# A change to a kernel

A Trainium2 kernel in raw Bass. Each change is traced through the code before it is run; then its result is given, and at the end why.

## The reference

~~~python
import numpy as np
import jax
import jax.numpy as jnp
def _softmax(x, axis=-1):
    return jax.nn.softmax(x, axis=axis)
def _gelu(x):
    return jax.nn.gelu(x, approximate=True)
def _silu(x):
    return jax.nn.silu(x)
def _sigmoid(x):
    return jax.nn.sigmoid(x)
def _layernorm(x, axis=-1, eps=1e-05):
    m = jnp.mean(x, axis=axis, keepdims=True)
    v = jnp.var(x, axis=axis, keepdims=True)
    return (x - m) / jnp.sqrt(v + eps)
def _scatter_add(tgt, idx, src, axis=0):
    return tgt.at[idx].add(src)
def _segment_sum(src, seg, n):
    return jax.ops.segment_sum(src, seg, n)
kernel_name = 'mk_macaron_d1_jaxref_r8_aa1f4d'
def setup_inputs(seed: int=0):
    np.random.seed(seed)
    _w = jnp.asarray
    def _L0_attn_setup():
        import jax, jax.numpy as jnp
        import numpy as np
        D_MODEL = 256
        N_HEADS = 32
        HEAD_DIM = D_MODEL // N_HEADS
        B, T = (4, 512)
        def _reference_tuple_inner(x, W_in, W_out, log_A, W_dt, b_dt):
            Bsz, Tlen, D = x.shape
            H, hd = log_A.shape
            xp = jnp.einsum('btd,ed->bte', x, W_in)
            dt = jax.nn.softplus(jnp.einsum('btd,hd->bth', xp, W_dt) + b_dt)
            A_cont = -jnp.exp(log_A)
            a = jnp.exp(dt[..., None] * A_cont)
            xh = xp.reshape(Bsz, Tlen, H, hd)
            def combine(c1, c2):
                a1, u1 = c1
                a2, u2 = c2
                return (a1 * a2, a2 * u1 + u2)
            _, ys = jax.lax.associative_scan(combine, (a, xh), axis=1)
            s = ys[:, -1]
            y = jnp.einsum('btd,ed->bte', ys.reshape(Bsz, Tlen, D), W_out)
            return (y, s)
        key = jax.random.key(seed)
        ks = jax.random.split(key, 6)
        return {'x': jax.random.normal(ks[0], (B, T, D_MODEL), dtype=jnp.float32), 'W_in': jax.random.normal(ks[1], (D_MODEL, D_MODEL), dtype=jnp.float32) * (1.0 / np.sqrt(D_MODEL)), 'W_out': jax.random.normal(ks[2], (D_MODEL, D_MODEL), dtype=jnp.float32) * (1.0 / np.sqrt(D_MODEL)), 'log_A': jax.random.normal(ks[3], (N_HEADS, HEAD_DIM), dtype=jnp.float32) * 0.02, 'W_dt': jax.random.normal(ks[4], (N_HEADS, D_MODEL), dtype=jnp.float32) * (1.0 / np.sqrt(D_MODEL)), 'b_dt': jax.random.normal(ks[5], (N_HEADS,), dtype=jnp.float32) * 0.02}
    _L0_attn_in = _L0_attn_setup()
    def _L0_ffn_setup():
        import jax, jax.numpy as jnp
        import numpy as np
        TOP_K = 4
        key = jax.random.key(seed)
        ks = jax.random.split(key, 9)
        B, T, D, H, NE = (2, 128, 256, 176, 16)
        s = 0.02
        return {'x': jax.random.normal(ks[0], (B, T, D), jnp.float32), 'gate_w': jax.random.normal(ks[1], (NE, D), jnp.float32) * s, 'gate_b': jax.random.normal(ks[2], (NE,), jnp.float32) * s, 'w1_shared': jax.random.normal(ks[3], (D, H), jnp.float32) * s, 'w2_shared': jax.random.normal(ks[4], (H, D), jnp.float32) * s, 'w3_shared': jax.random.normal(ks[5], (D, H), jnp.float32) * s, 'w1_routed': jax.random.normal(ks[6], (NE, D, H), jnp.float32) * s, 'w2_routed': jax.random.normal(ks[7], (NE, H, D), jnp.float32) * s, 'w3_routed': jax.random.normal(ks[8], (NE, D, H), jnp.float32) * s}
    _L0_ffn_in = _L0_ffn_setup()
    _d = {'L0_attn_x': _L0_attn_in['x'], 'L0_attn_W_in': _L0_attn_in['W_in'], 'L0_attn_W_out': _L0_attn_in['W_out'], 'L0_attn_log_A': _L0_attn_in['log_A'], 'L0_attn_W_dt': _L0_attn_in['W_dt'], 'L0_attn_b_dt': _L0_attn_in['b_dt'], 'L0_ffn_gate_w': _L0_ffn_in['gate_w'], 'L0_ffn_gate_b': _L0_ffn_in['gate_b'], 'L0_ffn_w1_shared': _L0_ffn_in['w1_shared'], 'L0_ffn_w2_shared': _L0_ffn_in['w2_shared'], 'L0_ffn_w3_shared': _L0_ffn_in['w3_shared'], 'L0_ffn_w1_routed': _L0_ffn_in['w1_routed'], 'L0_ffn_w2_routed': _L0_ffn_in['w2_routed'], 'L0_ffn_w3_routed': _L0_ffn_in['w3_routed']}
    _x0 = _d['L0_attn_x']
    _d['L0_attn_x'] = jax.random.normal(jax.random.fold_in(jax.random.key(seed), 1), (4, 512, 256), dtype=_x0.dtype)
    del _x0
    return _d
def reference(L0_attn_x, L0_attn_W_in, L0_attn_W_out, L0_attn_log_A, L0_attn_W_dt, L0_attn_b_dt, L0_ffn_gate_w, L0_ffn_gate_b, L0_ffn_w1_shared, L0_ffn_w2_shared, L0_ffn_w3_shared, L0_ffn_w1_routed, L0_ffn_w2_routed, L0_ffn_w3_routed):
    def _L0_attn_ref(x, W_in, W_out, log_A, W_dt, b_dt):
        import jax, jax.numpy as jnp
        import numpy as np
        D_MODEL = 256
        N_HEADS = 32
        HEAD_DIM = D_MODEL // N_HEADS
        B, T = (4, 512)
        def _reference_tuple_inner(x, W_in, W_out, log_A, W_dt, b_dt):
            Bsz, Tlen, D = x.shape
            H, hd = log_A.shape
            xp = jnp.einsum('btd,ed->bte', x, W_in)
            dt = jax.nn.softplus(jnp.einsum('btd,hd->bth', xp, W_dt) + b_dt)
            A_cont = -jnp.exp(log_A)
            a = jnp.exp(dt[..., None] * A_cont)
            xh = xp.reshape(Bsz, Tlen, H, hd)
            def combine(c1, c2):
                a1, u1 = c1
                a2, u2 = c2
                return (a1 * a2, a2 * u1 + u2)
            _, ys = jax.lax.associative_scan(combine, (a, xh), axis=1)
            s = ys[:, -1]
            y = jnp.einsum('btd,ed->bte', ys.reshape(Bsz, Tlen, D), W_out)
            return (y, s)
        return _reference_tuple_inner(x, W_in, W_out, log_A, W_dt, b_dt)[0]
    def _L0_ffn_ref(x, gate_w, gate_b, w1_shared, w2_shared, w3_shared, w1_routed, w2_routed, w3_routed):
        import jax, jax.numpy as jnp
        import numpy as np
        TOP_K = 4
        n_experts = w1_routed.shape[0]
        logits = jnp.einsum('ed,btd->bte', gate_w, x)
        scores = jax.nn.sigmoid(logits) + gate_b
        weights, indices = jax.lax.top_k(scores, TOP_K)
        weights = weights / weights.sum(-1, keepdims=True)
        shared_out = jax.nn.silu(x @ w1_shared) * (x @ w3_shared) @ w2_shared
        one_hot = jax.nn.one_hot(indices, n_experts, dtype=x.dtype)
        router_probs = (weights[..., None] * one_hot).sum(-2)
        h1 = jnp.einsum('btd,edc->btec', x, w1_routed)
        h2 = jnp.einsum('btd,edc->btec', x, w3_routed)
        h3 = jax.nn.silu(h1 * h2)
        experts_out = jnp.einsum('btec,ecd->bted', h3, w2_routed)
        routed_out = jnp.einsum('bted,bte->btd', experts_out, router_probs)
        return shared_out + routed_out
    x = L0_attn_x
    x = x + 0.5 * _L0_ffn_ref(_layernorm(x, axis=-1), L0_ffn_gate_w, L0_ffn_gate_b, L0_ffn_w1_shared, L0_ffn_w2_shared, L0_ffn_w3_shared, L0_ffn_w1_routed, L0_ffn_w2_routed, L0_ffn_w3_routed)
    x = x + _L0_attn_ref(_layernorm(x, axis=-1), L0_attn_W_in, L0_attn_W_out, L0_attn_log_A, L0_attn_W_dt, L0_attn_b_dt)
    x = x + 0.5 * _L0_ffn_ref(_layernorm(x, axis=-1), L0_ffn_gate_w, L0_ffn_gate_b, L0_ffn_w1_shared, L0_ffn_w2_shared, L0_ffn_w3_shared, L0_ffn_w1_routed, L0_ffn_w2_routed, L0_ffn_w3_routed)
    return x
_drawn_inputs = setup_inputs
def setup_inputs(seed=0):
    import zlib
    import numpy as np
    out = dict(_drawn_inputs(seed))
    spreads = {}
    factors = {'L0_attn_log_A': 8.0,
     'L0_attn_b_dt': 8.0,
     'L0_ffn_gate_w': 8.0,
     'L0_ffn_gate_b': 8.0,
     'L0_ffn_w1_shared': 6.333,
     'L0_ffn_w2_shared': 6.248,
     'L0_ffn_w3_shared': 6.244,
     'L0_ffn_w1_routed': 8.0,
     'L0_ffn_w2_routed': 8.0,
     'L0_ffn_w3_routed': 8.0}
    for name, (base, spread) in spreads.items():
        noise = np.random.default_rng([zlib.crc32(name.encode()), seed]).standard_normal(out[name].shape)
        drawn = base * np.exp(spread * noise) if base else spread * noise
        out[name] = jnp.asarray(drawn.astype(out[name].dtype))
    for name, factor in factors.items():
        out[name] = (out[name] * factor).astype(out[name].dtype)
    return out
~~~

## The kernel

This version passes the check below. Parts that the changes do not touch are left out, as marked.

~~~python
import concourse.bass as bass
from concourse import mybir
from contextlib import ExitStack
import numpy as np
B, T, D = 4, 512, 256
H = 176
NE, TOPK = 16, 4
HEADS = 32
P = 128
N = B * T
NT = N // P
DC = D // P
# ... lines 13 to 15 left out
NSLOT_MAX = (N * TOPK + NE * (P - 1)) // P
UN = 4
NS = NSLOT_MAX
NT_TE = -(-NS // UN) * UN
STEPS = NT + NS
LAG_X, LAG_H, LAG_T, LAG_Y = 0, 1, 2, 4
PE_UN = 2 * UN
NHD, NHA = 4, 2
PHASE_HIGHS = {9: (4, 0), 11: (4, 1), 13: (5, 0), 14: (5, 1)}
DVE_UP = (0, 1, 15)
# ... lines 26 to 36 stand in the diff
CHAIN_HIGHS = {2: (6, 7, 8, 9), 5: (10,), 8: (11,)}
PICK_HIGHS = {1: 12, 4: 13, 7: 14, 9: 15}
# ... lines 39 to 41 left out
EPS = 1e-5
# ... lines 43 to 45 left out
WE = W13 + W2C
GS = 2 * H + NE
WSH = DC * GS + W2C
MT = 2
CHUNKS = [(t, t + MT) for t in range(0, NT - MT, MT)] + [(t, t + 1) for t in range(NT - MT, NT)]
NMC = len(CHUNKS)
POOL_CHUNKS = 3
NEXT = [(0, NT - MT), (NT - MT, NT)]
M_LAG = 4
MAMBA_E = 12
MW = 3 * DC * D
UP_AGAIN = [sum(e >= MAMBA_E for e in u) for u in (DVE_UP, POOL_UP)]
SET_SIGMOID, SET_SQRT, SET_LN_EXP, SET_SILU = 2, 3, 6, 18
# ... lines 59 to 63 left out
def build(nc, x_d, w13r_d, w2r_d, w13s_d, w2s_d, wm_d, cst_d, hcst_d, out_d):
# ... lines 65 to 71 left out
    with ctx:
        def sb(name, shape, dt=f32):
            return ctx.enter_context(nc.sbuf_tensor(name, shape, dt))
        def sem(name):
            return ctx.enter_context(nc.semaphore(name))
        xn_dram = nc.dram_tensor("xn_scratch", (N, D), f32, kind="Internal").ap()
        sh_dram = nc.dram_tensor("shared_scratch", (N, D), f32, kind="Internal").ap()
# ... lines 79 to 86 left out
        mroom = nc.alloc_sbuf_tensor_at("mamba_room", [P, (NE - MAMBA_E) * 2 * WE], f32, offset=w_base + MAMBA_E * 2 * WE * 4)
        stage = [sb("stage0", [P, WSH]), sb("stage1", [P, WE])]
        xres = sb("xres", [P, NT, D])
# ... lines 90 to 119 left out
        mv = lg_room[:, NT * 6:NT * 8].rearrange("p (t s) -> p t s", s=2)
        veps = lg_room[:, NT * 8:NT * 9]
        ntmp = lg_room[:, NT * 9:NT * 10]
        rstd = sb("rstd", [P, NT])
        nmr = sb("nmr", [P, NT])
# ... lines 125 to 129 left out
        r0 = lambda a, b: rt[0][:, a:b]
        r1 = lambda a, b: rt[1][:, a:b]
# ... lines 132 to 145 left out
        place = r1(1040, 1042)
        place_tile = r1(1042, 1044)
        teq = r1(1128, 1128 + NT_TE).bitcast(f16).rearrange("p (h s) -> p h s", h=2)
        m_w = [stage[0][:, 0:512], stage[0][:, 512:1024], stage[1][:, 0:512]]
        m_xT = [mroom[:, b * 512:(b + 1) * 512] for b in range(2)]
        m_xp = mroom[:, 1024:1536]
        m_xn = [mroom[:, 1536 + b * 512:2048 + b * 512].rearrange("p (t d) -> p t d", t=MT) for b in range(2)]
# ... lines 153 to 159 stand in the diff
        xT4 = [[ring_r[:, (b * 2 + h) * 256:(b * 2 + h + 1) * 256] for h in range(2)] for b in range(4)]
        late = [w_routed[:, g, 0, :].bitcast(f32) for g in range(MAMBA_E, NE)]
        xn = [[late[(t // 4 + 2 * f) % 4][:, t % 4 * D:(t % 4 + 1) * D] for t in range(NT)] for f in range(2)]
        hidk = ([r1(256, 256 + H)] + [r1(512 + b * H, 512 + (b + 1) * H) for b in range(3)]
                + [r0(336 + b * H, 336 + (b + 1) * H) for b in range(4)]
                + [raw_shared[:, 0, DC * GS + b * H:DC * GS + (b + 1) * H] for b in range(2)]
                + [room[:, 4 * D:4 * D + H] for room in late]
# ... lines 167 to 192 left out
        s_cs = [sem(f"shared_fetched{b}") for b in range(4)]
        s_sw = [sem(f"shared_written{b}") for b in range(4)]
# ... lines 195 to 216 left out
        s_g = [sem(f"gathered{k}") for k in range(UN)]
# ... lines 218 to 229 left out
        s_yo = sem("y_out")
        s_yw = [sem(f"y_written{b}") for b in range(2)]
# ... lines 232 to 237 left out
        s_pkd = sem("picks_used")
        s_te = sem("tile_ends_ready")
# ... lines 240 to 248 stand in the diff
        s_wo = sem("mamba_out_loaded")
        s_dv = sem("dve_chain")
        s_fin = sem("layer_done")
        s_out = sem("out_written")
        m_s = {n: sem("m_" + n) for n in ("var2", "ln2", "r02", "scale2", "var", "ln", "r0", "scale", "xn", "xt", "xin", "xp", "xps", "z",
                                          "abs", "relu", "exp", "log", "sp", "a", "scan", "y", "res", "neg")}
        def tiles_of(k, ring):
# ... lines 256 to 278 stand in the diff
            return 16 * (f * tiles_of(b, 2) + (n - b + 1) // 2)
        def early_after(n):
            return max(4 * (n // TOPK) + EARLY_FIRST, EARLY_FIRST + 2 * n)
        def early_step(n):
            return early_after(n) + EARLY_ADD
# ... lines 284 to 303 left out
        def staggered(stages):
            for s in range(NMC + M_LAG):
                for lag, stage_of in stages:
# ... lines 307 to 309 left out
        def step(i, c, count, stages):
            for lag, stage in stages:
                if isinstance(i, int) and not 0 <= c - lag < count:
                    continue
                stage(i, c - lag)
# ... lines 315 to 326 stand in the diff
        def _(sp):
            x_v = x_d.rearrange("(t p) d -> p t d", p=P)
            for q in range(4):
                sp.dma_start(xres[:, 4 * q:4 * q + 4, :], x_v[:, 4 * q:4 * q + 4, :]).then_inc(s_x[q], 16)
                if q == 0:
                    sp.dma_start(cst[:, :], cst_d).then_inc(s_cst, 16)
                    sp.dma_start(raw_shared[:, 1, 0:DC * GS], w13s_d).then_inc(s_wsh, 16)
            sp.dma_start(w2_shared, w2s_d).then_inc(s_wsd, 16)
            sp.dma_start(hcst[:, :], hcst_d).then_inc(s_hcst, 16)
            def load_experts(g):
                e = slice(2 * g, 2 * g + 2)
                sp.dma_start(raw_routed[g][:, :, 1, 0:W13], w13r_d[e].rearrange("e p c -> p e c")).then_inc(s_we[g], 16)
                sp.dma_start(raw_routed[g][:, :, 1, W13:WE], w2r_d[e].rearrange("e p c -> p e c")
                             ).then_inc(s_we[g], 16)
            def load_late(e):
                lo = raw_routed[e // 2][:, e % 2, 1, :]
                sp.dma_start(lo[:, 0:W13], w13r_d[e]).then_inc(s_wf[e - MAMBA_E], 16)
                sp.dma_start(lo[:, W13:WE], w2r_d[e]).then_inc(s_wf[e - MAMBA_E], 16)
            def xn_out(f, t):
                sp.wait_ge(s_xn, f * NT + t + 1)
                sp.dma_start(xn_dram[t * P:(t + 1) * P, :], xn[f][t]).then_inc(s_xw[t // 4], 16)
            def y_out(f, i, c):
                j = i * UN + c
                sp.wait_ge(s_yo, f * NS + j + 1)
                sp.dma_start(ys_dram[ds(j * P, P), :], yb[c % 2]).then_inc(s_yw[c % 2], 16)
            def hid_out(f, t):
                sp.wait_ge(s_m, f * STEPS + t + 1)
                sp.dma_start(hid_dram[t * P:(t + 1) * P, :], hidk[t]).then_inc(s_hw[t // 4], 16)
            def shared_out(t):
                sp.wait_ge(s_eo, t + 1)
# ... lines 357 to 364 stand in the diff
                sp.dma_start(hidb[t % len(hidb)], hid_dram[t * P:(t + 1) * P, :]).then_inc(s_hl[t // 2], 16)
            for g in range(MAMBA_E // 2):
                load_experts(g)
            for f in range(2):
                if f == 1:
                    sp.wait_ge(m_s["res"], NMC)
# ... lines 371 to 378 left out
                for t in range(NT - LAG_HID if f else NT, NT):
# ... lines 380 to 386 stand in the diff
                        sp.wait_ge(s_hw[g], group(0))
# ... lines 388 to 398 stand in the diff
                    y_out(f, 0, j)
# ... lines 400 to 409 stand in the diff
                if t >= EARLY_TILES:
                    sp.wait_ge(s_cd, combined_to(1, t))
                sp.dma_start(o_v[:, t:t + 1, :], xres[:, t:t + 1, :]).then_inc(s_out, 16)
            sp.wait_ge(s_out, 16 * NT)
        @block.gpsimd
        def _(pool):
            def low(e, rows, cols):
                return pool.tensor_tensor(w_routed[0:rows, e, 1, cols], raw_routed[e // 2][0:rows, e % 2, 1, cols],
                                          w_routed[0:rows, e, 0, cols].bitcast(f32), ALU.subtract)
            def low_expert(f, e):
# ... lines 420 to 423 left out
                low(e, P, slice(W13, WE)).then_inc(s_wlo, 1)
                if e in POOL_UP:
                    low(e, P, slice(0, W13)).then_inc(s_wlo, 1)
            def norm(f, t):
# ... lines 428 to 430 left out
                if f == 1:
                    pool.wait_ge(m_s["scale2"], 1 if t < NEXT[0][1] else 2)
                    if t == 0:
                        pool.wait_ge(s_cd, combined_to(0, NT - 1))
# ... lines 435 to 438 left out
            def gather(f, j):
                if j >= UN:
                    pool.wait_ge(s_xt, f * STEPS + NT + j - UN + 1)
                pool.indirect_dma_start(xg[j % UN], None, xn_dram,
                                        bass.IndirectOffsetOnAxis(ap=tokidx[:, j:j + 1], axis=0)
                                        ).then_inc(s_g[j % UN], 16)
            def fetch_early(f, n):
                t, q = divmod(n, TOPK)
                if q == 0:
                    for b in range(2):
                        pool.wait_ge(s_yw[b], written(f, b, tiles_before(t)))
                if n >= ROWS:
                    pool.wait_ge(s_ea, f * EARLY + n - ROWS + 1)
                pool.indirect_dma_start(early_rows[n % ROWS], None, ys_dram[0:tiles_before(t) * P, :],
                                        bass.IndirectOffsetOnAxis(ap=si[:, n:n + 1], axis=0)
                                        ).then_inc(s_er[n % ROWS], 16)
# ... lines 455 to 470 stand in the diff
                                              ALU.mult, ALU.add)
                last.then_inc(m_s["xn"], 1)
            for f in range(2):
# ... lines 474 to 488 left out
                pool.wait_ge(s_y, (f + 1) * NS)
# ... lines 490 to 494 left out
        def _(act):
            def table(n):
                act.add_instruction(mybir.InstLoadActFuncSet(
                    name=nc.get_next_instruction_name(), act_func_set_id=n, engine=mybir.EngineType.Activation))
# ... lines 499 to 517 left out
            def deviation(n, tt):
                act.wait_ge(s_ln, n + 1)
                act.activation(rstd[:, tt], rstd[:, tt], ACT.Sqrt).then_inc(s_sd, 1)
            def act_x(base):
                def stage(i, c):
                    n, b = base + i * UN + c, c % 2
                    act.wait_ge(s_xt, n + 1)
                    act.wait_ge(s_h, n - 1)
                    act.activation(xT[b][0], p_xT[b][:, 0:DC * P], ACT.Copy).then_inc(s_xhi, 1)
                return stage
            def act_ht(f):
                def stage(i, c):
                    n, b = f * NS + i * UN + c, c % 2
                    act.wait_ge(s_ht, n + 1)
                    if f == 1 or not (isinstance(i, int) and c < 2):
                        act.wait_ge(s_y, n - 1)
                    act.activation(hT[b][0], p_hT[b][:, 0:2 * P], ACT.Copy).then_inc(s_hhi, 1)
                return stage
            def act_first(f, base):
                def stage(i, c):
                    n, b = i * UN + c, c % 2
                    act.wait_ge(s_h, base + n + 1)
                    if f == 1 or not (isinstance(i, int) and c < 2):
                        act.wait_ge(s_ht, f * NS + n - 1)
                    act.activation(up[b], p_h[b][:, H:2 * H], ACT.Copy).then_inc(s_a, 1)
                return stage
            def act_slot_out(f):
                def stage(i, c):
                    b = c % 2
                    act.wait_ge(s_y, f * NS + i * UN + c + 1)
# ... lines 548 to 553 stand in the diff
                    act.wait_ge(s_m, base + i * UN + c + 1)
                    act.activation(hid[c % 2][:, 0:HD + HB], hid[c % 2][:, 0:HD + HB], ACT.Silu).then_inc(s_s, 1)
                return stage
# ... lines 557 to 577 left out
            def evict_early(t):
                act.wait_ge(s_es, t + 1)
                if t >= 4:
                    act.wait_ge(s_sw[t % 4], 16 * (t // 4))
                act.activation(sh_out[t % 4], p_yE[t % 2][:, 0:D], ACT.Copy, scale=0.5).then_inc(s_eo, 1)
# ... lines 583 to 600 left out
            for f in range(2):
                base = f * STEPS
# ... lines 603 to 646 left out
                base += NT
                if f == 1:
                    for g in range(NG):
                        act.wait_ge(s_hw[g], group(0))
                else:
# ... lines 652 to 660 stand in the diff
                    act.activation(nega[:, :], cst[:, C_MB:C_MB + DC], ACT.Exp).then_inc(m_s["neg"], 1)
                    act.wait_ge(m_s["neg"], 1)
# ... lines 663 to 672 stand in the diff
                        act.wait_ge(m_s["var2"], g + 1)
                        act.activation(rstd[:, tt], veps[:, tt], ACT.Ln).then_inc(m_s["ln2"], 1)
                        act.wait_ge(m_s["ln2"], g + 1)
                        act.activation(rstd[:, tt], rstd[:, tt], ACT.Exp, scale=-0.5).then_inc(m_s["r02"], 1)
# ... lines 677 to 683 stand in the diff
                            last = act.activation(m_xn[c % 2][:, q, :], xres[:, t, :], ACT.Identity,
                                                  bias=nmr[:, t:t + 1], scale=rstd[:, t:t + 1])
# ... lines 686 to 694 left out
                            act.wait_ge(m_s["z"], c)
                        act.activation(m_xp[:, whole(c)], q_xp[c % 3][:, whole(c)], ACT.Copy).then_inc(m_s["xps"], 1)
                    def logarithm(c):
                        b = c % 2
                        act.wait_ge(m_s["z"], c + 1)
                        if c >= 2:
                            act.wait_ge(m_s["scan"], c - 1)
                        for q in range(DC):
                            qs = part(c, q)
                            bias = cst[:, C_MB + DC + q:C_MB + DC + q + 1]
# ... lines 705 to 708 left out
                        act.activation(m_t[b][:, whole(c)], m_t[b][:, whole(c)], ACT.Exp, scale=-1.0).then_inc(m_s["exp"], 1)
                        act.wait_ge(m_s["exp"], c + 1)
                        act.activation(m_t[b][:, whole(c)], m_t[b][:, whole(c)], ACT.Ln, bias=1.0).then_inc(m_s["log"], 1)
                    def decay(c):
                        act.wait_ge(m_s["sp"], c + 1)
                        for q in range(DC):
                            qs = part(c, q)
                            last = act.activation(m_t[c % 2][:, qs], m_t[c % 2][:, qs], ACT.Exp,
                                                  scale=nega[:, q:q + 1])
# ... lines 718 to 720 left out
        def _(dve):
            chain = [0]
            def link(ins):
                chain[0] += 1
                ins.then_inc(s_dv, 1)
                dve.wait_ge(s_dv, chain[0])
            def mark(ins):
                chain[0] += 1
                ins.then_inc(s_dv, 1)
                return chain[0]
# ... lines 731 to 737 left out
            def scales(n, first, end):
                tt = slice(first, end)
# ... lines 740 to 743 left out
            def dve_x(base):
                def stage(i, c):
                    b = c % 2
                    dve.wait_ge(s_xhi, base + i * UN + c + 1)
                    dve.tensor_tensor(xT[b][1], p_xT[b][:, 0:DC * P], xT[b][0].bitcast(f32),
                                      ALU.subtract).then_inc(s_xlo, 1)
                return stage
            def dve_ht(f):
                def stage(i, c):
                    b = c % 2
                    dve.wait_ge(s_hhi, f * NS + i * UN + c + 1)
                    dve.tensor_tensor(hT[b][1][:, 0:P], p_hT[b][:, 0:P], hT[b][0][:, 0:P].bitcast(f32), ALU.subtract)
                    rest = hT[b][0][64:P, P:2 * P]
                    dve.tensor_tensor(rest, p_hT[b][64:P, P:2 * P], rest.bitcast(f32), ALU.subtract).then_inc(s_hlo, 1)
                return stage
            def dve_product(base):
                def stage(i, c):
                    b = c % 2
                    dve.wait_ge(s_a, base + i * UN + c + 1)
                    dve.tensor_tensor(hid[b][:, HD:HD + HB], p_h[b][:, P:H], up[b][:, P:H], ALU.mult)
                    dve.tensor_tensor(hid[b][:, 0:H], p_h[b][:, 0:H], up[b], ALU.mult).then_inc(s_m, 1)
# ... lines 765 to 853 left out
            def pick(f, t):
# ... lines 855 to 865 left out
                dve.tensor_tensor(pickB[t % 3], i4[:, 0:NS, 0].unsqueeze(1).broadcast_to((P, TOPK, NS)),
                                  p_hii[:, q].unsqueeze(2).broadcast_to((P, TOPK, NS)), ALU.is_equal).then_inc(s_pkb, 1)
# ... lines 868 to 877 left out
            def add_early(f):
                def stage(i, c):
                    for n in range(EARLY):
                        if early_step(n) == c + LAG_T + 1:
                            row_added(f, n)
                return stage
            def row_added(f, n):
                t, r = n // TOPK, n % ROWS
# ... lines 886 to 920 stand in the diff
                if 2 * pair >= EARLY_TILES:
                    dve.wait_ge(s_cd, combined_to(1, min(2 * pair + 1, NT - 2)))
                dve.scalar_tensor_tensor(xp, p_yS[pair % 4][:, :], 0.5, xp, ALU.mult, ALU.add).then_inc(s_sa, 1)
            def combine_last(t):
                if t == NT - 1:
                    dve.wait_ge(s_sa, NT // 2)
                for q in range(TOPK):
# ... lines 928 to 933 stand in the diff
                    last = statistics(t)
                return last
            def shared_up():
                dve.wait_ge(s_shi, 1)
                up = slice(0, DC * GS)
                dve.tensor_tensor(w_shared[:, 1, up], raw_shared[:, 1, up], w_shared[:, 0, up].bitcast(f32),
                                  ALU.subtract).then_inc(s_slo, 1)
            for f in range(2):
                base = f * STEPS
# ... lines 943 to 977 left out
                for e in DVE_UP:
                    if f == 0 or e >= MAMBA_E:
# ... lines 980 to 986 stand in the diff
                dve.wait_ge(s_ea, (f + 1) * EARLY)
                if f == 1:
# ... lines 989 to 996 stand in the diff
                            last = statistics(t)
                        link(last)
                        for t in tiles(c):
                            last = dve.bn_aggr(mv[:, t, :], stats[:, t, :])
# ... lines 1001 to 1027 stand in the diff
                    def scan(c):
                        dve.wait_ge(m_s["a"], c + 1)
# ... lines 1030 to 1052 left out
                    def next_variances(g):
# ... lines 1054 to 1056 left out
                        tt = slice(*NEXT[g])
# ... lines 1058 to 1066 left out
        def _(pe):
# ... lines 1068 to 1079 left out
            def pe_x(f, base):
                def stage(i, c):
                    b, k = c % 2, c % UN
                    pe.wait_ge(s_g[k], 16 * (f * tiles_of(k, UN) + i * (PE_UN // UN) + c // UN + 1))
                    if isinstance(i, int) and c < 2:
                        pe.wait_ge(s_xlo, base + c - 1)
                    for q in range(DC):
                        last = pe.transpose(p_xT[b][:, q * P:(q + 1) * P], xg[k][:, q * P:(q + 1) * P], ident)
                    last.then_inc(s_xt, 1)
                return stage
            def pe_hidden(base):
                def stage(i, c):
                    n, b = base + i * PE_UN + c, c % 2
                    w = routed_weights(c)
                    pe.wait_ge(s_xlo, n + 1)
                    if isinstance(i, int) and c < 2:
                        pe.wait_ge(s_m, n - 1)
                    mm3(p_h[b][:, 0:2 * H], [(xT[b][0][:, q * P:(q + 1) * P], xT[b][1][:, q * P:(q + 1) * P],
                                              w(P, 0, q * 2 * H, 2 * H), w(P, 1, q * 2 * H, 2 * H)) for q in range(DC)]
                        ).then_inc(s_h, 1)
                return stage
            def pe_out(f):
                def stage(i, c):
                    n, b = f * NS + i * PE_UN + c, c % 2
                    w = routed_weights(c)
                    pe.wait_ge(s_hlo, n + 1)
                    if f == 1 or not (isinstance(i, int) and c < 2):
                        pe.wait_ge(s_yo, n - 1)
                    hi, lo = hT[b]
                    for q, (a, v) in enumerate([(hi[:, 0:P], w(P, 0, W13, D)),
                                                (lo[:, 0:P], w(P, 0, W13, D)),
                                                (hi[:, 0:P], w(P, 1, W13, D)),
                                                (hi[:, P:2 * P], w(P, 0, W13 + D, D)),
                                                (hi[:, P:2 * P], w(P, 1, W13 + D, D))]):
                        last = pe.matmul(p_y[b][:, 0:D], a, v, start=(q == 0), stop=(q == 4))
                    last.then_inc(s_y, 1)
                return stage
            def pe_ht(f, base):
                def stage(i, c):
                    n, b = base + i * PE_UN + c, c % 2
                    pe.wait_ge(s_s, f * NS + i * PE_UN + c + 1)
                    if f == 1 and isinstance(i, int) and c < 2:
                        pe.wait_ge(s_hlo, NS + c - 1)
                    pe.transpose(p_hT[b][:, 0:P], hid[b][:, 0:P], ident)
                    pe.transpose(p_hT[b][:, P:2 * P], hid[b][:, P:2 * P], ident
                                 ).then_inc(s_ht, 1)
# ... lines 1126 to 1189 left out
            def count(f):
# ... lines 1191 to 1210 left out
            for f in range(2):
                base = f * STEPS
# ... lines 1213 to 1330 left out
~~~

## The check

Each version is built for the chip and then run in the instruction-level simulator with its race detector on. The run must end, and the outputs must be finite and agree with the reference within bounds. A version can fail by a data race, a semaphore race, a deadlock, NaN or inf, wrong values, a read of memory that it has not written, or a refusal by the build. The simulator fills memory that was never written with NaN and refuses most reads of bytes that still belong to an earlier tile. The race detector takes semaphore waits and drains, with what follows from them, as order. Queue order serves between TensorE's matmuls and transposes, except in the row-tile case below; on another engine it does not order a compute instruction's write after an earlier compute instruction's read, whatever the distance. It also counts as data races, when nothing orders them, two engines on one PSUM bank and 32-partition quadrant, reads included; two matmuls from different row tiles of one tiling mode into one bank and quadrant; and two Pool instructions in which different Q7 cores both read or both write the same 16 partitions, the cores being counted from each operand's start partition. A wait on an engine's compute instruction covers its earlier compute instructions. Most reads of SBUF or PSUM bytes last written under another tensor's name are refused, padding included.

## Change 1, to the kernel above

~~~diff
--- before.py
+++ after.py
@@ -26,11 +26,17 @@
 POOL_UP = tuple(e for e in range(NE) if e not in DVE_UP)
 LAG_HID = 5
 NG = NT // 4
-TERMS = TOPK + 1
 EARLY_TILES = 8
 EARLY = EARLY_TILES * TOPK
 ROWS = 6
 EARLY_FIRST, EARLY_ADD = 29, 3
+LATE = NT - EARLY_TILES
+ROOMS = 6
+SHARED_FIRST, SHARED_ROUND = 6, 8
+SHARED_BEHIND = (0, 5, 13, 21, 32)
+MEASURED = 6
+SCALED = ((0, 4), (4, EARLY_TILES))
+TABLE_AFTER = 76
 SH_BEFORE, SH_ENDS = 2, 11
 HID_AHEAD = 6
 SUMS_AFTER = {9: (0, 1), 10: (2,), 11: (3,), 12: (4,), 13: (5,), 14: (6, 7)}
@@ -153,7 +159,11 @@
         m_y = [mroom[:, 2560 + b * 512:3072 + b * 512] for b in range(2)]
         early_rows = [r1(0, D), r1(D, 2 * D), r1(864, 864 + D), lg_room[:, 0:D],
                       raw_shared[:, 0, DC * GS:DC * GS + D], raw_shared[:, 0, DC * GS + D:WSH]]
-        cg = [mroom[:, 3584 + b * TERMS * D:3584 + (b + 1) * TERMS * D].rearrange("p (k d) -> p k d", k=TERMS) for b in range(4)]
+        cg = [mroom[:, 3584 + b * TOPK * D:3584 + (b + 1) * TOPK * D].rearrange("p (k d) -> p k d", k=TOPK) for b in range(ROOMS)]
+        shared_rows = [r0(b * D, (b + 1) * D) for b in range(4)]
+        early_stats = r1(1120, 1168).rearrange("p (t s) -> p t s", s=6)
+        early_mv = r1(1168, 1184).rearrange("p (t s) -> p t s", s=2)
+        early_veps, early_tmp = r1(1184, 1192), r1(1192, 1200)
         cgl = [mroom[:, b * TOPK * D:(b + 1) * TOPK * D].rearrange("p (k d) -> p k d", k=TOPK) for b in range(NT - EARLY_TILES)]
         hidb = [r0(b * H, (b + 1) * H) for b in range(HID_AHEAD)]
         hidb += [mroom[:, 8 * TOPK * D + b * H:8 * TOPK * D + (b + 1) * H] for b in range(8)]
@@ -240,9 +250,9 @@
         s_ted = sem("tile_experts_summed")
         s_rt = sem("tile_experts_ready")
         s_ti = sem("token_indices_ready")
-        s_cg = [[sem(f"combine_gathered{b}_{q}") for q in range(TOPK)] for b in range(4)]
-        s_cl = [sem(f"last_rows_gathered{b}") for b in range(3)]
-        s_ct = [sem(f"last_tile_gathered{q}") for q in range(TOPK)]
+        s_cg = [sem(f"late_rows_gathered{b}") for b in range(ROOMS)]
+        s_ct = [[sem(f"last_rows_gathered{b}_{q}") for q in range(TOPK)] for b in range(LATE - ROOMS)]
+        s_sf = sem("shared_added_first")
         s_cd = sem("combined")
         s_er = [sem(f"early_row_fetched{r}") for r in range(ROWS)]
         s_ea = sem("early_added")
@@ -256,23 +266,18 @@
             return -(-(NS - k) // ring)
         def highs(f, e):
             return e - NHD + 1 if f == 0 else NE - NHD + e - MAMBA_E + 1
-        def late_terms(f, t):
-            return (TERMS if f == 0 else TOPK) if t >= EARLY_TILES else 1 if f == 0 else 0
         def combined_before(f, t):
-            return sum(late_terms(g, u) for g in range(f + 1) for u in range(t if g == f else NT))
+            return TOPK * (f * LATE + max(0, t - EARLY_TILES))
         def combined_to(f, t):
             pair = t // 2
             if tile_by_tile(f, pair):
                 return combined_before(f, t + 1)
-            return combined_before(f, 2 * pair) + 2 * (late_terms(f, t) - 1) + t % 2 + 1
-        def fetches(f, t):
-            return f * tiles_of_late(t % 4) + (t - EARLY_TILES) // 4 + 1
+            return combined_before(f, 2 * pair) + 2 * (TOPK - 1) + t % 2 + 1
         def gathered(f, t, q):
-            if f == 0 or t < EARLY_TILES + 4:
-                return s_cg[t % 4][q], 16 * fetches(f, t)
-            return (s_cl[t - EARLY_TILES - 4], 16 * TOPK) if t < NT - 1 else (s_ct[q], 16)
-        def tiles_of_late(b):
-            return sum(t % 4 == b for t in range(EARLY_TILES, NT))
+            i = t - EARLY_TILES
+            return (s_cg[i], 16 * TOPK * (f + 1)) if i < ROOMS else (s_ct[i - ROOMS][q], 16 * (f + 1))
+        def scaled(c):
+            return 1 if c < 2 else 2 if c < 4 else c - 1
         def tiles_before(t):
             return min(NS, 4 * (t + 1) + NE - 1)
         def written(f, b, n):
@@ -315,12 +320,13 @@
         def pipeline(eng, count, stages, un=UN, looped=None):
             last = max(lag for lag, _ in stages)
             depth = last + 2
-            bodies = ((looped or count) - depth) // un
+            bodies = ((count if looped is None else max(looped, depth)) - depth) // un
             for c in range(depth):
                 step(0, c, count, stages)
-            with eng.Fori(0, bodies) as i:
-                for c in range(depth, depth + un):
-                    step(i, c, count, stages)
+            if bodies:
+                with eng.Fori(0, bodies) as i:
+                    for c in range(depth, depth + un):
+                        step(i, c, count, stages)
             for c in range(depth + bodies * un, count + last):
                 step(0, c, count, stages)
         @block.sync
@@ -357,8 +363,8 @@
                 sp.dma_start(sh_dram[t * P:(t + 1) * P, :], sh_out[t % 4]).then_inc(s_sw[t % 4], 16)
             def shared_in(t):
                 if t >= 4:
-                    sp.wait_ge(s_cd, combined_to(0, t - 4))
-                sp.dma_start(cg[t % 4][:, TOPK, :], sh_dram[t * P:(t + 1) * P, :]).then_inc(s_cs[t % 4], 16)
+                    sp.wait_ge(s_sf, t - 3)
+                sp.dma_start(shared_rows[t % 4], sh_dram[t * P:(t + 1) * P, :]).then_inc(s_cs[t % 4], 16)
             def hid_in(t):
                 if t >= len(hidb):
                     sp.wait_ge(s_st, (t - len(hidb)) // 2 + 1)
@@ -380,7 +386,7 @@
                     hid_out(f, t)
                 for t in range(NT if f == 0 else 0):
                     shared_out(t)
-                for k in range(UN):
+                for k in range(UN if f else 0):
                     y_out(f, 0, k)
                 if f == 1:
                     for g in range(NG):
@@ -388,11 +394,19 @@
                     sp.wait_ge(s_rt, 2)
                     for t in range(HID_AHEAD):
                         hid_in(t)
-                if f == 0:
+                else:
                     sp.wait_ge(s_et, NT)
                     sp.wait_ge(s_rt, 1)
+                    for b in range(4):
+                        sp.wait_ge(s_sw[b], 16 * (NT // 4))
+                    for r in range(NT // 4):
+                        for t in range(4 * r, 4 * r + 4):
+                            shared_in(t)
+                        for j in range(SHARED_BEHIND[r], SHARED_BEHIND[r + 1]):
+                            y_out(0, 0, j)
+                    sp.wait_ge(s_sf, NT)
                     sp.dma_start(stage[0][:, 0:1024], wm_d[:, 0:1024]).then_inc(s_wm, 16)
-                with sp.Fori(1, NS // UN) as i:
+                with sp.Fori(1 if f else SHARED_BEHIND[-1] // UN, NS // UN) as i:
                     for k in range(UN):
                         y_out(f, i, k)
                 for j in range(NS // UN * UN, NS):
@@ -400,10 +414,8 @@
                 if f == 0:
                     sp.wait_ge(s_ea, EARLY)
                     sp.dma_start(stage[1][:, 0:512], wm_d[:, 1024:MW]).then_inc(s_wo, 16)
-                    for b in range(4):
-                        sp.wait_ge(s_sw[b], 16 * (NT // 4))
-                for t in range(HID_AHEAD if f else 0, NT):
-                    hid_in(t) if f else shared_in(t)
+                for t in range(HID_AHEAD if f else NT, NT):
+                    hid_in(t)
             o_v = out_d.rearrange("(t p) d -> p t d", p=P)
             for t in range(NT):
                 sp.wait_ge(s_sa, t // 2 + 1)
@@ -455,16 +467,16 @@
             def combine(f, t):
                 for b in range(2):
                     pool.wait_ge(s_yw[b], written(f, b, tiles_before(t)))
-                if f == 0 and t >= EARLY_TILES + 4:
-                    pool.wait_ge(s_cd, combined_to(f, t - 4))
+                if f == 0 and t >= EARLY_TILES + ROOMS:
+                    pool.wait_ge(s_cd, combined_to(f, t - ROOMS))
                 for q in range(TOPK):
                     n = t * TOPK + q
-                    room = cgl[t - EARLY_TILES] if f else cg[t % 4]
+                    room = cgl[t - EARLY_TILES] if f else cg[(t - EARLY_TILES) % ROOMS]
                     pool.indirect_dma_start(room[:, q, :], None, ys_dram[0:tiles_before(t) * P, :],
                                             bass.IndirectOffsetOnAxis(ap=si[:, n:n + 1], axis=0)
                                             ).then_inc(gathered(f, t, q)[0], 16)
             def normalise(c):
-                pool.wait_ge(m_s["scale"], c + 1)
+                pool.wait_ge(m_s["scale"], scaled(c))
                 pool.wait_ge(m_s["xt"], c - 1)
                 for q, t in enumerate(tiles(c)):
                     last = pool.tensor_scalar(m_xn[c % 2][:, q, :], xres[:, t, :], rstd[:, t:t + 1], nmr[:, t:t + 1],
@@ -548,6 +560,18 @@
                     if not (isinstance(i, int) and i * UN + c < 2):
                         act.wait_ge(s_yw[b], 16 * (f * tiles_of(b, 2) + i * (UN // 2) + c // 2))
                     act.activation(yb[b], p_y[b][:, 0:D], ACT.Copy).then_inc(s_yo, 1)
+                return stage
+            def early_root(g):
+                tt = slice(*SCALED[g])
+                act.wait_ge(m_s["var"], g + 1)
+                act.activation(rstd[:, tt], early_veps[:, tt], ACT.Ln).then_inc(m_s["ln"], 1)
+                act.wait_ge(m_s["ln"], g + 1)
+                act.activation(rstd[:, tt], rstd[:, tt], ACT.Exp, scale=-0.5).then_inc(m_s["r0"], 1)
+            def act_roots(f):
+                def stage(i, c):
+                    if f == 0 and isinstance(i, int) and c == TABLE_AFTER:
+                        table(SET_LN_EXP)
+                        early_root(0)
                 return stage
             def act_silu(base):
                 def stage(i, c):
@@ -652,9 +676,7 @@
                     for b in range(4):
                         act.wait_ge(s_sw[b], 16 * (NT // 4))
                 pipeline(act, NS, [(LAG_H + 1, act_first(f, base)), (LAG_T + 1, act_ht(f)), (LAG_X, act_x(base)),
-                                   (LAG_H + 1, act_silu(base)), (LAG_Y + 1, act_slot_out(f))])
-                if f == 0:
-                    table(SET_LN_EXP)
+                                   (LAG_H + 1, act_silu(base)), (LAG_Y + 1, act_slot_out(f)), (LAG_Y + 1, act_roots(f))])
                 for pair in range(NT // 2 if f else 0):
                     copy_hidden(pair)
                 if f == 0:
@@ -663,10 +685,14 @@
                     act.activation(nega[:, :], nega[:, :], ACT.Copy, scale=-1.0).then_inc(m_s["neg"], 1)
                     act.wait_ge(m_s["neg"], 2)
                     def root(c):
+                        if c == 1:
+                            early_root(1)
+                        if c < EARLY_TILES // MT:
+                            return
                         tt = slice(*CHUNKS[c])
-                        act.wait_ge(m_s["var"], c + 1)
+                        act.wait_ge(m_s["var"], scaled(c))
                         act.activation(rstd[:, tt], veps[:, tt], ACT.Ln).then_inc(m_s["ln"], 1)
-                        act.wait_ge(m_s["ln"], c + 1)
+                        act.wait_ge(m_s["ln"], scaled(c))
                         act.activation(rstd[:, tt], rstd[:, tt], ACT.Exp, scale=-0.5).then_inc(m_s["r0"], 1)
                     def next_root(g):
                         tt = slice(*NEXT[g])
@@ -677,7 +703,7 @@
                     def normalise(c):
                         if c >= NMC - POOL_CHUNKS:
                             return
-                        act.wait_ge(m_s["scale"], c + 1)
+                        act.wait_ge(m_s["scale"], scaled(c))
                         if c >= 2:
                             act.wait_ge(m_s["xt"], c - 1)
                         for q, t in enumerate(tiles(c)):
@@ -886,35 +912,56 @@
                 dve.wait_ge(s_er[r], 16 * rows_fetched(f, n))
                 if n % TOPK:
                     dve.wait_ge(s_ea, f * EARLY + n)
+                elif f == 0:
+                    dve.wait_ge(s_sf, t + 1)
                 dve.scalar_tensor_tensor(xres[:, t, :], early_rows[r], wk[:, n:n + 1], xres[:, t, :],
                                          ALU.mult, ALU.add).then_inc(s_ea, 1)
+            def measured(t):
+                dve.wait_ge(s_ea, (t + 1) * TOPK)
+                return dve.bn_stats(early_stats[:, t, :], xres[:, t, :])
+            def spread(g):
+                tt = slice(*SCALED[g])
+                for t in range(*SCALED[g]):
+                    last = dve.bn_aggr(early_mv[:, t, :], early_stats[:, t, :])
+                link(last)
+                dve.tensor_scalar(early_veps[:, tt], early_mv[:, tt, 1], EPS, None, ALU.add).then_inc(m_s["var"], 1)
+            def shared_rows_first(f):
+                def stage(i, c):
+                    r, b = divmod(c - SHARED_FIRST, SHARED_ROUND)
+                    if f or not 0 <= r < NT // 4 or b >= 4:
+                        return
+                    t = 4 * r + b
+                    dve.wait_ge(s_cs[b], 16 * (r + 1))
+                    dve.tensor_tensor(xres[:, t, :], xres[:, t, :], shared_rows[b], ALU.add).then_inc(s_sf, 1)
+                return stage
+            def measure_early(f):
+                def stage(i, c):
+                    for t in range(MEASURED if f == 0 else 0):
+                        if c == early_step(t * TOPK + TOPK - 1) + 1:
+                            mark(measured(t))
+                    if f == 0 and c == early_step(SCALED[0][1] * TOPK - 1) + 3:
+                        dve.wait_ge(s_dv, chain[0])
+                        spread(0)
+                return stage
             def add(f, t, q, wait):
                 if wait is not None:
                     dve.wait_ge(s_cd, wait)
                 dve.wait_ge(*gathered(f, t, q))
                 n = t * TOPK + q
-                rows = cgl[t - EARLY_TILES] if f else cg[t % 4]
+                rows = cgl[t - EARLY_TILES] if f else cg[(t - EARLY_TILES) % ROOMS]
                 dve.scalar_tensor_tensor(xres[:, t, :], rows[:, q, :], wk[:, n:n + 1], xres[:, t, :],
                                          ALU.mult, ALU.add).then_inc(s_cd, 1)
-            def add_fetched(t):
-                dve.wait_ge(s_cs[t % 4], 16 * (t // 4 + 1))
-                dve.tensor_tensor(xres[:, t, :], xres[:, t, :], cg[t % 4][:, TOPK, :], ALU.add).then_inc(s_cd, 1)
             def combine_first(pair, halves):
-                done = combined_before(0, 2 * pair)
                 if tile_by_tile(0, pair):
                     for b in halves:
-                        add_fetched(2 * pair + b)
+                        t = 2 * pair + b
                         for q in range(TOPK):
-                            add(0, 2 * pair + b, q, done + b * TERMS + q + 1)
-                else:
-                    late = 2 * pair >= EARLY_TILES
-                    for b in range(2 if late else 0):
-                        dve.wait_ge(s_cg[(2 * pair + b) % 4][TOPK - 1], 16 * fetches(0, 2 * pair + b))
+                            add(0, t, q, combined_before(0, t) + q if q else None)
+                    return
+                done = combined_before(0, 2 * pair)
+                for q in range(TOPK):
                     for b in range(2):
-                        add_fetched(2 * pair + b)
-                    for q in range(TOPK if late else 0):
-                        for b in range(2):
-                            add(0, 2 * pair + b, q, done + 2 * q + b + 1)
+                        add(0, 2 * pair + b, q, done + 2 * q + b - 1 if q else None)
             def shared_sum(pair):
                 xp = xres[:, 2 * pair:2 * pair + 2, :].rearrange("p o d -> p (o d)")
                 dve.wait_ge(s_sy, pair + 1)
@@ -928,6 +975,27 @@
                     add(1, t, q, combined_before(1, t) + q if q else None)
                 for pair in SUMS_AFTER.get(t, ()):
                     shared_sum(pair)
+            newton = [0]
+            def newton_on(n, r, v, w, mean, shift, ready, count, done):
+                if n == 0:
+                    dve.wait_ge(ready, count)
+                    newton[0] = mark(dve.tensor_tensor(w, r, r, ALU.mult))
+                    return
+                dve.wait_ge(s_dv, newton[0])
+                if n == 1:
+                    newton[0] = mark(dve.tensor_tensor(w, w, v, ALU.mult))
+                elif n == 2:
+                    newton[0] = mark(dve.tensor_scalar(w, w, -0.5, 1.5, ALU.mult, ALU.add))
+                elif n == 3:
+                    newton[0] = mark(dve.tensor_tensor(r, r, w, ALU.mult))
+                else:
+                    dve.scalar_tensor_tensor(shift, mean, -1.0, r, ALU.mult, ALU.mult).then_inc(done, 1)
+            def newton_step(n, tt, ready, count, done):
+                newton_on(n, rstd[:, tt], veps[:, tt], ntmp[:, tt], mv[:, tt, 0], nmr[:, tt], ready, count, done)
+            def early_newton(n, g):
+                tt = slice(*SCALED[g])
+                newton_on(n, rstd[:, tt], early_veps[:, tt], early_tmp[:, tt], early_mv[:, tt, 0], nmr[:, tt],
+                          m_s["r0"], g + 1, m_s["scale"])
             def quarter(q):
                 dve.wait_ge(s_x[q], 16)
                 for t in range(4 * q, 4 * q + 4):
@@ -980,7 +1048,11 @@
                         low_up(f, e)
                 base += NT
                 pipeline(dve, NS, [(LAG_H + 1, dve_product(base)), (LAG_T + 1, add_early(f)), (LAG_T + 1, dve_ht(f)),
-                                   (LAG_X, dve_x(base))], looped=EARLY_FIRST)
+                                   (LAG_X, dve_x(base)), (LAG_X, shared_rows_first(f)), (LAG_X, measure_early(f))],
+                         looped=EARLY_FIRST if f else 0)
+                if f == 0:
+                    for n in range(5):
+                        early_newton(n, 0)
                 for n in range(EARLY):
                     if early_step(n) >= NS + LAG_T + 1:
                         row_added(f, n)
@@ -989,8 +1061,13 @@
                     for t in range(EARLY_TILES, NT):
                         combine_last(t)
                 else:
-                    newton = [0]
+                    for t in range(MEASURED, EARLY_TILES):
+                        last = measured(t)
+                    link(last)
+                    spread(1)
                     def combined(c):
+                        if c < EARLY_TILES // MT:
+                            return
                         combine_first(tiles(c)[0] // 2, [t % 2 for t in tiles(c)])
                         dve.wait_ge(s_cd, combined_to(0, tiles(c)[-1]))
                         for t in tiles(c):
@@ -1001,27 +1078,17 @@
                         link(last)
                         tt = slice(*CHUNKS[c])
                         dve.tensor_scalar(veps[:, tt], mv[:, tt, 1], EPS, None, ALU.add).then_inc(m_s["var"], 1)
-                    def newton_step(n, ranges, ready, done):
+                    def own_step(n):
                         def stage_of(c):
-                            tt = slice(*ranges[c])
-                            r, v, w = rstd[:, tt], veps[:, tt], ntmp[:, tt]
-                            if n == 0:
-                                dve.wait_ge(ready, c + 1)
-                                newton[0] = mark(dve.tensor_tensor(w, r, r, ALU.mult))
-                                return
-                            dve.wait_ge(s_dv, newton[0])
-                            if n == 1:
-                                newton[0] = mark(dve.tensor_tensor(w, w, v, ALU.mult))
-                            elif n == 2:
-                                newton[0] = mark(dve.tensor_scalar(w, w, -0.5, 1.5, ALU.mult, ALU.add))
-                            elif n == 3:
-                                newton[0] = mark(dve.tensor_tensor(r, r, w, ALU.mult))
-                            else:
-                                dve.scalar_tensor_tensor(nmr[:, tt], mv[:, tt, 0], -1.0, r, ALU.mult, ALU.mult
-                                                         ).then_inc(done, 1)
+                            if c == 1:
+                                early_newton(n, 1)
+                            if c >= EARLY_TILES // MT:
+                                newton_step(n, slice(*CHUNKS[c]), m_s["r0"], scaled(c), m_s["scale"])
                         return stage_of
-                    own = [newton_step(n, CHUNKS, m_s["r0"], m_s["scale"]) for n in range(5)]
-                    following = [newton_step(n, NEXT, m_s["r02"], m_s["scale2"]) for n in range(5)]
+                    def next_step(n):
+                        return lambda g: newton_step(n, slice(*NEXT[g]), m_s["r02"], g + 1, m_s["scale2"])
+                    own = [own_step(n) for n in range(5)]
+                    following = [next_step(n) for n in range(5)]
                     def softplus(c):
                         dve.wait_ge(m_s["log"], c + 1)
                         dve.tensor_tensor(m_t[c % 2][:, whole(c)], m_t[c % 2][:, whole(c)], m_r[c % 2][:, whole(c)], ALU.add).then_inc(m_s["sp"], 1)
~~~

### Trace

**Step 1. The diff, hunk by hunk.**
- Constants: `TERMS` goes. `LATE` = 8, `ROOMS` = 6, and `SHARED_*`, `MEASURED` = 6, `SCALED`, `TABLE_AFTER` = 76 arrive.
- Buffers: `cg` has 6 rooms of 1024 columns in `mroom`. `shared_rows` is r0 0:1024. `early_stats`, `early_mv`, `early_veps`, `early_tmp` are r1 1120:1200.
- Semaphores: `s_cg` is one per room, `s_ct` is 2x4, `s_cl` goes, `s_sf` is new.
- Count helpers: `combined_before`, `combined_to`, `gathered`, `scaled`.
- `pipeline` may run with no loop.
- SP: `shared_in` interleaves with `y_out`; the old `s_cd` wait becomes `s_sf`.
- Pool: `combine` uses 6 rooms; `normalise` waits `scaled(c)`.
- ACT: `early_root`, `act_roots`, a moved table load, new counts in `root` and `normalise`.
- DVE: shared adds and statistics move into the phase 0 pipeline, the late adds are recounted, and the Newton steps are split.

**Step 2. Space in `mroom`.** W13 = 704 and W2C = 512 follow from the slices, so WE = 1216. The room holds 4·2·1216 = 9728 columns. `cg` ends at 3584 + 6·1024 = 9728, an exact fit. `m_y` ends at 3584.

**Step 3. SP against DVE: can the rounds deadlock?** NS = (8192 + 2032)//128 = 79. The DVE shared adds fall at steps 6-9, 14-17, 22-25 and 30-33.
- Round 1: the add at step 14 needs `shared_in(4)`, issued behind `y_out` 4. Slot 4 needs `dve_ht(4)`, at step 7.
- In reverse, `shared_in(7)` waits `s_sf` ≥ 4, reached at step 9. By then ACT needs at most slot_out(4), which needs `y_out` 2, already issued.
- Round 3: `shared_in(15)` waits `s_sf` ≥ 12, DVE step 25. ACT slot_out(20) then needs `y_out` 18, and 0..20 are issued.
- Last: `s_sf` = 16 at step 33, with slots 0..31 issued. `Fori(8, 19)` takes 32..75 and the tail takes 76..78. Each slot is written once, and no cycle appears.

**Step 4. Reuse of `shared_rows`.** `shared_in(t)` waits `s_sf` ≥ t-3, which covers the add that read room t%4. The load of `stage[0]` comes after `sp.wait_ge(s_sf, NT)`. DRAM reads follow `s_sw[b]` ≥ 64. The ranges are ordered.

**Step 5. Late adds.** Pair 4 has done = 0. Adds q0b0 and q0b1 bring `s_cd` to 1 and 2; q1b0 waits 0+2+0-1 = 1 and q1b1 waits 2. `combined_to(0, 8)` = 7, which is q3b0. Pool tile 14 reuses room 0 after 7, tile 15 room 1 after 8. Is the first add to `xres[:, 8, :]` ordered after its shared add, with `wait` None? Its gather waits for `tiles_before(8)` = 51 slots, and slots from 32 are written only after SP's `s_sf` wait. That closes it transitively. Room waits are 64·(f+1) for four DMAs each: the full count, as the Trainium skill's DMA page on completion increments requires.

**Step 6. Count of `var` and `scale`.** `spread(0)` gives 1, `spread(1)` 2, chunk 4 gives 3, chunk 8 gives 7. `scaled` returns 1, 1, 2, 2, 3..7. The counts agree.

**Step 7. ACT table.** `act_roots` has lag 5, so c = 76 is step 81. The ACT loop has depth 7 and 18 bodies, so the tail starts at step 79 and `i` is the integer 0. The last Silu (lag 2) is at step 80. `early_root(0)` waits `var` 1. That is incremented by `spread(0)` at DVE step early_step(15)+3 = 65; the table load at step 81 stands behind the last Silu at step 80, so the table does not change under a Silu.

**Step 8. DVE pipeline range.** `looped=0` gives max(0, 5) - 5 = 0 bodies, so all steps are static, c = 0..81 (count + last = 79 + 3). `step` skips a stage unless `0 <= c - lag < count`. A lag-0 stage therefore runs only for c = 0..78.

**Step 9. Which tiles does `measure_early` reach?** early_step(n) = max(4·(n//4)+29, 29+2n) + 3 = 32 + 2n for all n here.
- t = 0: n = 3, early_step 38, measured at c = 39.
- t = 3: n = 15, early_step 62, measured at 63; `spread(0)` at 65 waits `chain[0]`, so it is complete.
- t = 4: n = 19, early_step 70, measured at 71.
- t = 5: n = 23, early_step 78, due at c = 79.

Does c = 79 run with `LAG_X` = 0? The condition 0 <= 79 < 79 is false, so the stage is skipped. `add_early` escapes this by lag 3 and its shifted condition, but `measure_early` has neither.

**Step 10. Is tile 5 measured elsewhere?** After the pipeline the only call is `for t in range(MEASURED, EARLY_TILES)`, tiles 6 and 7. `combined(c)` returns for c < 4, so `statistics(5)` no longer runs in its place. No printed line writes `early_stats[:, 5, :]`.

**Step 11. What does the read find?** `spread(1)` runs `bn_aggr(early_mv[:, 5, :], early_stats[:, 5, :])` over r1 1150:1156. These bytes lie in `teq`, r1 1128:1208, an f16 view of the same `rt[1]`, at its slots 44..55 of half 0. Its name suggests a comparison mask of 0s and 1s; the writing line is left out. Zero words there would be zero element counts, and an aggregate divided by a zero total gives 0/0. If part of that range was never written, the fill is NaN as well. Only nonzero words in place of the counts could give finite garbage.

**Step 12. Where it goes.** `early_veps` of tile 5 feeds `Ln`, `Exp`, the Newton steps, `rstd[:, 5]` and `nmr[:, 5]`. Chunk 2's `normalise` puts them into `m_xn`, and the projections, scan and residual carry them to the output. No wait hangs, since `spread(1)` and `m_s["var"]` still fire.

**Step 13. Remaining place: `early_stats` over `teq`.** Early writes start at step 39. By then DVE has waited on ACT copies that follow PE's later transposes, and a wait on an engine's compute instruction covers its earlier compute instructions, so a PE read of `teq` is ordered. Any other users of r1 1120:1128 would be in left-out lines.

**Step 14. Weighing.** The missing tile 5 statistics are certain on every schedule. Semaphore counts, rooms and SP interleaving trace clean. The open point is only the form of the damage: zero counts in the leftover bytes point to NaN, a finite mask to wrong values, unwritten bytes to a refused read. NaN is the most likely forecast, with wrong values second.

Verdict before the run: it produces NaN or inf (chance of passing: 5 in 100).

### Result

The version produced NaN or inf.

~~~text
NonfiniteError: stage1 has 127 nan elements, 24.8046875%
~~~

## Trying a fix

Steps 9 to 11 found it. The 127 NaNs are 24.8046875% of 512, matching 128 partitions by the four tiles of `spread(1)`, with tile 5 bad; `stage1` is likely behind `rt[1]`. Tile 5 must be measured: `MEASURED = 5` hands it to the loop after the pipeline.

~~~diff
--- before.py
+++ after.py
@@ -35,5 +35,5 @@
 SHARED_FIRST, SHARED_ROUND = 6, 8
 SHARED_BEHIND = (0, 5, 13, 21, 32)
-MEASURED = 6
+MEASURED = 5
 SCALED = ((0, 4), (4, EARLY_TILES))
 TABLE_AFTER = 76
~~~

The pipeline now measures tiles 0 to 4, the last at c = 71, inside 0..78. The later loop takes 5, 6 and 7, and `link(last)` orders all three before `spread(1)`. Tile 5 waits for `s_ea` 24, reached by the row added at step 78, so no new wait hangs. No semaphore total or buffer moves. The remaining risk is a second fault further on, in the recounted late adds or left-out lines. Chance of passing: 80 in 100.

The patched version failed with a data race.

~~~text
RaceCondition: Single-core race (core 0)
WRITE(ring_f) without proper synchronization with prior op READ(ring_f) that updates y_written0 to 640, but this WRITE only waited on y_written0 >= 624. The prior op is SDMA packets on HWDGE queue of SP (qSPDynamicHW) engines 0,1,2,3,4,5,6,7,8,9,10,11,12,13,14,15 (#155 on engine 0).
Prior Instruction I-309 :  SP DMACopy wait:S[y_out]>=79 out=[dt.float32@ys_scratch_set+2555904:[[256, 128], [1, 256]]] in=[dt.float32@ring_f_set+1536:[[2048, 128], [1, 256]]] queue=qSPDynamicHW mode=Copy oob_is_err=True cce_op=AluOpType.bypass single_packet=False ant_dge_precooked=True  update:S[y_written0]+=16
Current Instruction I-2327 : ACT Activation wait:S[m_z]>=2 out=[dt.float32@ring_f_set+1536:[[2048, 128], [1, 256]]] in=[dt.float32@bank1_set:[[512, 128], [1, 256]], dt.float32@cst_set+195:[[197, 128], [1, 1]], 1, 0] func=ActivationFunctionType.Relu 
~~~

### A second try, on top of the first

The NaN fault is gone; it hid a race that change 1 also made. `I-309` is `y_out` of slot 78, reading `yb[0]` and bringing `s_yw[0]` to 40·16 = 640. `I-2327`, a Relu behind `m_z` 2, likely the second chunk's, overwrites those columns. ACT knows only 624, from `act_slot_out(78)`, which waited for slot 76. Before, SP issued every `shared_in` behind the last `y_out`; on the same rings a later write follows an earlier read, so `s_cs`, `add_fetched` and `m_s["var"]` ordered ACT. Change 1 issues every `shared_in` by slot 32. ACT must wait for the full counts itself. Slot 77 leaves the same gap on `yb[1]`, 608 known against 624, so both buffers get a wait, before ACT's first Mamba instruction rather than beside one Relu.

~~~diff
--- before.py
+++ after.py
@@ -681,4 +681,6 @@
                     copy_hidden(pair)
                 if f == 0:
+                    for b in range(2):
+                        act.wait_ge(s_yw[b], written(0, b, NS))
                     act.activation(nega[:, :], cst[:, C_MB:C_MB + DC], ACT.Exp).then_inc(m_s["neg"], 1)
                     act.wait_ge(m_s["neg"], 1)
~~~

`written(0, b, NS)` gives 640 and 624, the phase 0 totals, so the waits cover the last reads of both buffers. They cannot hang: ACT has done every `act_slot_out` by then, and SP's last `y_out` waits for nothing later. Phase 1 increments follow SP's wait on `m_s["res"]`, hence ACT's waits. The risk is another order that `s_cs` once carried to an engine other than ACT, in left-out lines. Chance of passing: 80 in 100.

The patched version passed the check.

The pass bears out both causes: missing tile 5 statistics and an unordered overwrite of `yb`. The patch cures both on the simulator; it was not run on a chip. The wait on `s_yw[1]` was not tested alone. By the same ring order the count 640 on `s_yw[0]` already covers the read of slot 77, whose DMA SP issued just before that of slot 78 on the same queue and with the same shape, so the wait on `s_yw[1]` adds no order that is needed. The waits do not stand before ACT's first Mamba instruction, as the second try says: `early_root(0)` has run in the pipeline by then. Standing before `nega`, they also hold back `early_root(1)` and the first chunk's `normalise`, which touch no `yb`, so that overlap with the last y writes is given up. `logarithm`, before the second chunk, may be another place; the lines that lay out the first chunk's buffers are left out.

## Why change 1 failed

`step` runs a lag-0 stage only for c in 0..78, and `measure_early` is such a stage. Before the change `combined` took the statistics of every chunk after the pipeline, outside that range.

The second fault follows from what a DMA's issue order had supplied. On one ring a later packet's write comes after an earlier packet's read, so a completed `shared_in` once told its waiter that the earlier `y_out` reads were over. Moving those loads ahead removed that order. The second try's "ACT must wait for the full counts itself" is too strict: a wait through another engine that ACT follows would also do.

A chip would be harmed by the first fault too: the missing statistics are arithmetic, though leftover bytes might give finite garbage. The second is a true race: without the waits, only timing keeps the Relu behind the DMA's read of slot 78.

The trace in hindsight. Steps 8 to 10 decided the first failure, and they hold.

Step 14's "The open point is only the form of the damage" is false: with tile 5 measured, the run stopped on a race over `yb`. Its "Semaphore counts, rooms and SP interleaving trace clean" is false for the same reason, since the new interleaving made that race. Steps 3 and 4 checked the moved `shared_in` loads for deadlock and for reuse of their own rooms, and no step asked what their old place behind the last `y_out` had ordered.

Step 11 rested on a guess about the mask in `teq`, and step 13 on unprinted users of that range. The result shows NaN rather than a refused read, but not that zero counts caused it. The 127 elements are one short of 128 partitions, so one partition's leftover bytes seem to have given a finite value.

To carry over. When per-item work moves into a software pipeline at a step computed from the item, compare the last due step with the range that the stage's own lag allows, and check that the loop after the pipeline starts at the first item not reached. When a DMA moves ahead of others on its queue, ask which buffer reuse relied on its completion coming after their reads.
